# A change to a kernel

A Trainium2 kernel in raw Bass for eight cores. Each change is traced through the code before it is run; then its result is given, and at the end why.

## The inputs

From the reference program:

~~~python
kernel_name = 'mk_seq_postln_d1_jaxref_r4_5ff36b'
~~~

The reference program's inputs, by name, type and shape, before any split over the cores:

~~~text
L0_attn_x: float32 [8, 512, 256]
L0_attn_W_disp: float32 [256, 256]
L0_attn_W_val: float32 [256, 256]
L0_attn_rel_pos_emb: float32 [64, 16]
L0_attn_strain_fused_w: float32 [32, 16]
L0_attn_strain_fused_b: float32 [32]
L0_attn_pos_proj_w: float32 [16, 16]
L0_attn_bond_out_w: float32 [1, 16]
L0_attn_damage_out_w: float32 [1, 16]
L0_attn_damage_out_b: float32 [1]
L0_attn_c_proj_w: float32 [256, 256]
L0_ffn_W1: float32 [1024, 256]
L0_ffn_b1: float32 [1024]
L0_ffn_W2: float32 [256, 1024]
L0_ffn_b2: float32 [256]
~~~

## The kernel

This version passes the check below. Parts that the changes do not touch are left out, as marked.

~~~python
import concourse.bass as bass
from concourse import mybir
from concourse.alu_op_type import AluOpType as ALU
from contextlib import ExitStack
ACT = mybir.ActivationFunctionType
AX_X = mybir.AxisListType.X
F32 = mybir.dt.float32
BF16 = mybir.dt.bfloat16
CORES = 8
P = 128
T, C = 512, 256
NH, HS, BD = 16, 16, 16
W = 64
FF = 4 * C
EPS = 1e-5
FEAT = 2 * BD
UW = P // FEAT
HG = 4
HPG = NH // HG
CC = C // P
TB = T // P
UNITS = W // UW
GRP = 4
ROUNDS = UNITS // GRP
RW = UW * GRP
KB = T // W
BAND = 2 * W
VW = HS + 1
PARTS = 2
SLOTH = NH // PARTS
ROW = NH * BAND
FC = FF // P
QUAD = 32
MASKED = -1e30
SLOTS = 7
WARM = 8
LEAD = 5
ALL = TB * UNITS
OUT_AT = (4, 4, 8, 8, 0, 12, 8, 12, 16, 12, 4, 0, -4, 40, 64, 76)
TURN_AT = (4, 20, 12, 16, 0, 20, 28, 24, 24, 20, 16, 12, 20, 48, 52, 56)
TANH_AT = (32, 28, 20, 16, 16, 44, 40, 40, 36, 28, 28, 24, 100, 140, 132, 120)
COMBINE_AT = (36, 28, 20, 16, 28, 40, 36, 32, 36, 28, 24, 20, 92, 96, 100, 112)
MASK_AT = (36, 32, 20, 16)
MAX_AT = (24, 32, 24, 140)
EARLY_MAX_AT = (356,)
EXP_AT = (36, 48, 40, 124)
BAND_AT = ((44, 52, 52, 180), (56, 56, 56, 192), (60, 64, 60, 204), (68, 68, 68, 216))
COPY_AT = ((48, 56, 92, 188), (56, 60, 92, 220), (60, 64, 96, 236), (68, 68, 112, 244))
WEIGH_AT = ((52, 64, 60, 208), (64, 68, 64, 212), (68, 72, 84, 248), (72, 72, 88, 252))
ATTN_AT = (72, 72, 132, 268)
TURN_ATTN_AT = (80, 80, 116, 276)
ATTN_OUT_AT = (76, 76, 160, 272)
PROJECT_AT = (80, 80, 120, 280)
STATS_AT = (80, 80, 196, 308)
RSTD_AT = (84, 80, 168, 240)
NORM_AT = (84, 84, 216, 316)
TOKENS_AT = (88, 92, 208, 304)
TOKENS_OUT_AT = (92, 88, 248, 328)
HIDDEN_AT = ((96, 104, 224, 312), (96, 108, 228, 320), (100, 108, 232, 324), (104, 108, 236, 336))
GELU_AT = ((108, 104, 264, 352), (116, 108, 296, 356))
FEED_AT = ((104, 108, 240, 340), (112, 108, 260, 348))
FEED_STATS_AT = (116, 140, 288, 332)
FEED_RSTD_AT = (124, 136, 220, 344)
RESULT_AT = (124, 140, 324, 360)
LAST = 364
BEAT = 4
FILL_AT = (296, 316, 328, 336, 344, 348, 360, 380, 384, 392, 404, 484, 512, 520, 540, 544, 548, 552, 556, 560)
FILL = 2
EARLY_ATTN_AT = (524,)
LATE_TURN_AT = (528, 584)
DISP_AT = (12, 16, 20)
DISP_OUT_AT = (16, 20, 24)
FEAT_AT = (8, 16, 24, 32)
FEAT_OUT_AT = (8, 20, 28, 40)
FEAT_PARTS = ((1, 2), (2, 4))
VALUES_AT = (36, 52, 68, 92)
VALUES_OUT_AT = (44, 64, 72, 112)
ABS_AT = (8, 12, 16, 16)
TOTAL_AT = (20,)
TOTAL_OUT_AT = (20,)
TERN_AT = (44, 80, 92, 108)
PAIR = 2
NP = HPG // PAIR
CHUNKS = HG + 2
CARRIED = tuple(range(TB))
DVE_HEADS = 9
POOL_HEADS = NH - DVE_HEADS
CHUNK_ORDER = (("past", 2), ("past", 3), ("past", 0), ("now", 3), ("past", 1), ("now", 2))
def chunk_on_act(k):
    return k % 2 == 1
def first_token(b, wbase):
    return max(0, W - UW - wbase) if b == 0 else 0
def unit_offset(g):
    u = g % UNITS
    return RW * (u // GRP) + UW * (GRP - 1 - u % GRP)
def post_ln_block(nc, xT, x_rows, dispT, strain_pack, diag_pack, small_pack, bias_rows, val_proj, w1T, w2T, out):
    feat = nc.dram_tensor("features", (FEAT, NH, T), F32, kind="Internal").ap()
    scratch = nc.dram_tensor("band_scratch", (2, P, NH * BAND), F32, kind="Internal").ap()
    with ExitStack() as ctx:
        def sb(name, *shape, dtype=F32):
            return ctx.enter_context(nc.sbuf_tensor(name, list(shape), dtype))
        def sem(name):
            return ctx.enter_context(nc.semaphore(name))
        ring = sb("ring", P, SLOTS, NH, P)
        shift = sb("shift", P, NP, UW - 1 + T)
        past = sb("past", P, NH, W + T)
        now0 = sb("now0", P, POOL_HEADS, P)
        now = sb("now", P, POOL_HEADS, T - P)
        xp = sb("xp", P, CC, W + T)
        xt = sb("xt", P, TB, C)
        lg_sb = sb("lg_sb", P, 2, UW * P)
        th = sb("th", P, 2, PARTS, RW * SLOTH)
        E_ = sb("E_", P, 2, PARTS, W * SLOTH)
        mx_early = sb("mx_early", P, PARTS, SLOTH)
        band = sb("band", P, PARTS, BAND, SLOTH)
        pt_sb = sb("pt_sb", P, 2, HPG, P)
        V1 = sb("V1", P, KB, NH, VW)
        rden = sb("rden", P, NH)
        o_sb = sb("o_sb", P, C)
        oT_sb = sb("oT_sb", P, CC, P)
        x1T = sb("x1T", P, CC, P)
        hT = sb("hT", P, FC, P)
        stats = sb("stats", P, 2 * TB, 6)
        mv = sb("mv", P, 2 * TB, 2)
        ve = sb("ve", P, 2 * TB)
        rstd = sb("rstd", P, 2 * TB)
        minus_half = sb("minus_half", P, 1)
        group_w = sb("group_w", P, PAIR, UW, FEAT)
        diag_w = sb("diag_w", P, PAIR, HG, FEAT)
        small = sb("small", P, GRP * 32 + 2 + FEAT + W)
        vp = sb("vp", P, 2, CC, C)
        w1 = sb("w1", P, CC, FF)
        w2 = sb("w2", P, FC, C)
        biases = sb("biases", QUAD, P + C)
        bias_part = sb("bias_part", QUAD, P + C, dtype=BF16)
        bias_parts = sb("bias_parts", 3 * QUAD, P + C, dtype=BF16)
        chunk_row = sb("chunk_row", 3 * QUAD, FC, dtype=BF16)
        ones_bf = sb("ones_bf", 3 * QUAD, P, dtype=BF16)
        ident = sb("ident", P, P)
        ones = sb("ones", P, P)
        mask = sb("mask", P, W)
        posb = sb("posb", P, UNITS)
        half_bias = sb("half_bias", P, 1)
        tern = sb("tern", P, 10)
        wlog = small[:, 0:GRP * 32].rearrange("p (s n) -> p s n", s=GRP)
        sbias = small[:, GRP * 32:GRP * 32 + 1]
        dbias = small[:, GRP * 32 + 1:GRP * 32 + 2]
        ppw = small[0:BD, GRP * 32 + 2:GRP * 32 + 2 + FEAT]
        rel = small[0:BD, GRP * 32 + 2 + FEAT:GRP * 32 + 2 + FEAT + W]
        feat_sb = band[:].rearrange("p a s h -> p (a s h)").rearrange("p (g n) -> p g n", g=HPG)
        wtmp = hT[:].rearrange("p f t -> p (f t)")
        wd = pt_sb[:, 0, :, :].rearrange("p h t -> p (h t)").rearrange("p (c n) -> p c n", c=CC)
        wv, cp = vp[:, 0, :, :], vp[:, 1, :, :]
        def ps(name):
            return ctx.enter_context(nc.psum_tensor(name, [P, 512], F32))
        lg_ps = [ps("lg_ps0"), ps("lg_ps1")]
        lt_ps = ps("lt_ps")
        now_ps = ctx.enter_context(nc.psum_tensor("now_ps", [P, 3 * HPG, P], F32))
        turn_ps, sum_ps = ps("turn_ps"), ps("sum_ps")
        disp_in, small_in, x_in, rest_in, rows_in = sem("disp_in"), sem("small_in"), sem("x_in"), sem("rest_in"), sem("rows_in")
        vp_in, w_in, xt_in = sem("vp_in"), [sem("w1_in"), sem("w2_in")], sem("xt_in")
        zeros_done, pool_made, ident_made = sem("zeros_done"), sem("pool_made"), sem("ident_made")
        parts_made = sem("parts_made")
        group_in, diag_zero, diag_in = sem("group_in"), sem("diag_zero"), sem("diag_in")
        pos_full, pos_made, half_bias_made = sem("pos_full"), sem("pos_made"), sem("half_bias_made")
        tern_sum, tern_tot, tern_step, tern_done = sem("tern_sum"), sem("tern_tot"), sem("tern_step"), sem("tern_done")
        scratch_zero = sem("scratch_zero")
        disp_full, disp_evac = sem("disp_full"), sem("disp_evac")
        now_full = sem("now_full")
        past_full, chunk_act, chunk_dve = sem("past_full"), sem("chunk_act"), sem("chunk_dve")
        late_evac = sem("late_evac")
        feat_full, feat_evac = sem("feat_full"), sem("feat_evac")
        feat_out = sem("feat_out")
        past_in = {first: sem(f"past_in{first}") for first, _ in FEAT_PARTS}
        now_in = {first: sem(f"now_in{first}") for first, _ in FEAT_PARTS}
        diff_dve, diff_pool = sem("diff_dve"), sem("diff_pool")
        gelu_done, slot_used = sem("gelu_done"), sem("slot_used")
        lg_evac, lt_full = sem("lg_evac"), sem("lt_full")
        tanh_done, logit_done = sem("tanh_done"), sem("logit_done")
        masked = sem("masked")
        max_step, max_done, sub_done, exp_done = sem("max_step"), sem("max_done"), sem("sub_done"), sem("exp_done")
        skew_out = [[sem(f"skew_out{i}_{j}") for j in range(2)] for i in range(2)]
        band_in = [sem(f"band_in{i}") for i in range(PARTS)]
        pt_full, pt_evac, pv_done = sem("pt_full"), sem("pt_evac"), sem("pv_done")
        den_done, o_norm = sem("den_done"), sem("o_norm")
        v_full, v_evac = sem("v_full"), sem("v_evac")
        ot_full, ot_evac, cp_full = sem("ot_full"), sem("ot_evac"), sem("cp_full")
        sum_done, stat_done, aggr_done = sem("sum_done"), sem("stat_done"), sem("aggr_done")
        ve_done, rstd_done, norm_done = sem("ve_done"), sem("rstd_done"), sem("norm_done")
        xt_full, xt_evac = sem("xt_full"), sem("xt_evac")
        h_full, h_gelu = sem("h_full"), sem("h_gelu")
        f2_full = sem("f2_full")
        stored = sem("stored")
        def wait(eng, s, n):
            if n > 0:
                eng.wait_ge(s, n)
        def due(step, at):
            return [b for b in range(TB) if step == BEAT * UNITS * (b + 1) + at[b]]
        def rounds_due(step, at):
            return [r for r in range(len(at)) if step == BEAT * GRP * (r + 1) + at[r]]
        def listed(step, at):
            return [n for n in range(len(at)) if step == at[n]]
        past_bank = (lg_ps[0], lg_ps[1], lt_ps, turn_ps)
        def chunk_bank(k):
            kind, hg = CHUNK_ORDER[k]
            if kind == "past":
                return past_bank[hg][:].rearrange("p (h t) -> p h t", h=HPG)
            return sum_ps[:].rearrange("p (h t) -> p h t", h=HPG) if hg == HG - 1 else now_ps[:, DVE_HEADS:3 * HPG, :]
        def chunk_made(k):
            return (past_full if CHUNK_ORDER[k][0] == "past" else now_full), 1
        def chunk_home(k):
            kind, hg = CHUNK_ORDER[k]
            if kind == "past":
                return past[:, HPG * hg:HPG * (hg + 1), W:W + P]
            first = max(HPG * hg, DVE_HEADS) - DVE_HEADS
            return now0[:, first:HPG * (hg + 1) - DVE_HEADS, :]
        def head_parts(b):
            return (slice(0, 1), slice(1, 2)) if b == TB - 1 else (slice(0, PARTS),)
        mx, mx_last = (now_ps[:, DVE_HEADS + 1, NH * n:NH * (n + 1)].rearrange("p (a s) -> p a s", a=PARTS)
                       for n in range(2))
        def by_head(b, first, last):
            return E_[:, b % 2, :, SLOTH * first:SLOTH * last].rearrange("p a (w s) -> p a s w", s=SLOTH)
        def maxima(b, parts):
            n = parts.stop - parts.start
            return mx[:, parts, :].unsqueeze(3).to_broadcast([P, n, SLOTH, W]).rearrange("p a s w -> p a w s")
        def by_offset(b, parts):
            return E_[:, b % 2, parts, :].rearrange("p a (w s) -> p a w s", s=SLOTH)
        def logits_of(y):
            return lt_ps[:, RW * NH * y:RW * NH * (y + 1)].rearrange("p (a n) -> p a n", a=PARTS)
        def feature_tokens(b):
            return (P - UW if b == 0 else b * P), (b + 1) * P
        def band_bank(b, n):
            if b == TB - 1:
                return now_ps[:, HPG * (n % 2):HPG * (n % 2 + 1), :].rearrange("p h t -> p (h t)")
            return turn_ps[:]
        def spare_bank():
            return now_ps[:, 2 * HPG:3 * HPG, :].rearrange("p h t -> p (h t)")
        def weigh_bank(b, n):
            if b == TB - 1:
                return lt_ps[:] if n < HG - 1 else spare_bank()
            return sum_ps[:]
        def turned_bank(b, c):
            return now_ps[:, 0, :] if b == TB - 1 and c else turn_ps[:, c * P:(c + 1) * P]
        def paired(bank):
            return bank.rearrange("p (r n t) -> p r n t", r=PAIR, n=NP)
        def output_head(g, m):
            row, group = divmod(g, PAIR)
            return NH // 2 * group + HPG * (m // PAIR) + PAIR * (m % PAIR) + row
        def hidden_bank(b, n):
            if b == TB - 1:
                return lg_ps[1][:] if n == 0 else spare_bank()
            return (sum_ps, turn_ps)[n][:]
        def chunks_out(eng, n):
            on_act = sum(chunk_on_act(k) for k in range(n))
            wait(eng, chunk_act, on_act)
            wait(eng, chunk_dve, n - on_act)
        def chunks_ready(eng):
            chunks_out(eng, CHUNKS)
        def pool_chunks_ready(eng):
            on_act = [k for k in range(CHUNKS) if chunk_on_act(k)]
            eng.wait_ge(chunk_act, len(on_act))
            eng.wait_ge(chunk_dve, 1)
        def features_ready(eng, b):
            if b == 0:
                chunks_ready(eng)
            else:
                for first, last in FEAT_PARTS:
                    if first <= b:
                        eng.wait_ge(past_in[first], 16 * UW)
                        eng.wait_ge(now_in[first], 16 * UW)
        def weight_half(n, part):
            v = (w1[:].rearrange("p a b -> p (a b)"), w2[:].rearrange("p a b -> p (a b)"))[n]
            return v[:, part * FC * P:(part + 1) * FC * P]
        def skewed(b, part, half):
            dst = bass.AP(tensor=scratch.tensor, offset=((b % 2) * P + half * W) * ROW + (part * BAND + 1) * SLOTH,
                          ap=[[ROW + SLOTH, W], [1, W * SLOTH]])
            return dst, E_[half * W:(half + 1) * W, b % 2, part, :]
        units = range(0, BEAT * ALL, BEAT)
        STEPS = BEAT * ALL + LAST + 1
        block = ctx.enter_context(nc.Block())
        @block.sync
        def _(sp):
# ... lines 283 to 291 left out
            for hg in range(HG):
                sp.dma_start(diag_w[QUAD * hg:QUAD * (hg + 1), :, hg, :],
                             diag_pack[0:QUAD, 0:PAIR * FEAT].rearrange("p (r f) -> p r f", r=PAIR)).then_inc(diag_in, 16)
            sp.dma_start(w1[:], w1T.rearrange("(c p) n -> p c n", p=P)).then_inc(w_in[0], 16)
            sp.dma_start(w2[:], w2T.rearrange("(c p) n -> p c n", p=P)).then_inc(w_in[1], 16)
            sp.dma_start(vp[:], val_proj.rearrange("a (c p) n -> p a c n", p=P)).then_inc(vp_in, 16)
            sp.dma_start(xt[:], x_rows.rearrange("(n p) c -> p n c", p=P)).then_inc(xt_in, 16)
            def skew(b, part):
                sp.wait_ge(exp_done, 2 * b + part + 1)
                for half in range(1 if b == TB - 1 else 2):
                    sp.dma_start(*skewed(b, part, half)).then_inc(skew_out[b % 2][part], 16)
            def load_bands(b):
                for part in range(PARTS):
                    sp.wait_ge(skew_out[b % 2][part], 32 * (b // 2 + 1))
                    wait(sp, pt_full, HG * (b - 1) + 2 * part + 2 if b else 0)
                    sp.dma_start(band[:, part, :, :].rearrange("p s h -> p (s h)"),
                                 scratch[b % 2, :, part * BAND * SLOTH:(part + 1) * BAND * SLOTH]).then_inc(band_in[part], 16)
            def store(b):
                sp.wait_ge(norm_done, 2 * b + 2)
                sp.dma_start(out[b * P:(b + 1) * P, :], xt[:, b, :]).then_inc(stored, 16)
# ... lines 312 to 330 left out
            for b in range(TB):
                if b >= 2:
                    for part in range(PARTS):
                        sp.wait_ge(band_in[part], 16 * (b - 1))
                for part in range(2):
                    skew(b, part)
                load_bands(b)
                if b >= 1:
                    store(b - 1)
            store(TB - 1)
            sp.wait_ge(stored, 16 * TB)
        @block.scalar
        def _(act):
            def gelu(g):
                b, lo = g // UNITS, first_token(g // UNITS, unit_offset(g))
                v = ring[:, g % SLOTS, :, lo:P]
                u = unit_offset(g) // UW
                act.wait_ge(diff_dve, g + 1)
                act.wait_ge(diff_pool, g + 1)
                nc.scalar.activation(v, v, ACT.Gelu, bias=posb[:, u:u + 1]).then_inc(gelu_done, 1)
            def chunk_out(k):
                act.wait_ge(*chunk_made(k))
                nc.scalar.copy(chunk_home(k), chunk_bank(k)).then_inc(chunk_act, 1)
            def damage_tanh(r):
                act.wait_ge(lt_full, r + 1)
                wait(act, logit_done, r - 1)
                nc.scalar.activation(th[:, r % 2, :, :], logits_of(1), ACT.Tanh, bias=half_bias[:], scale=0.5).then_inc(tanh_done, 1)
            def exponentials(b):
                for parts in head_parts(b):
                    act.wait_ge(sub_done, 2 * b + parts.stop)
                    e = E_[:, b % 2, parts, :].rearrange("p a n -> p (a n)")
                    nc.scalar.activation(e, e, ACT.Exp).then_inc(exp_done, parts.stop - parts.start)
                    if b == TB - 1:
                        act.wait_ge(exp_done, 2 * b + parts.stop)
                        act.dma_start(*skewed(b, parts.start, 1)).then_inc(skew_out[b % 2][parts.start], 16)
            def hidden_gelu(b, n):
                act.wait_ge(h_full, 2 * b + n + 1)
                wait(act, f2_full, b)
                nc.scalar.activation(hT[:, 4 * n:4 * n + 4, :].rearrange("p f t -> p (f t)"), hidden_bank(b, n),
                                     ACT.Gelu).then_inc(h_gelu, 1)
            def late_turn(n):
                if n == 0:
                    act.wait_ge(ot_full, TB + 1)
                    act.wait_ge(cp_full, TB - 1)
                else:
                    act.wait_ge(xt_full, TB + 1)
                    act.wait_ge(h_full, 2 * (TB - 1))
                nc.scalar.copy((oT_sb, x1T)[n][:, 1, :], turned_bank(TB - 1, 1)).then_inc(late_evac, 1)
            def weight_size(n, part):
                act.wait_ge(w_in[n], 16)
                wait(act, tern_sum, 2 * n + part)
                nc.scalar.activation(wtmp, weight_half(n, part), ACT.Abs,
                                     accum_out=tern[:, 2 * n + part:2 * n + part + 1]).then_inc(tern_sum, 1)
            act.dma_start(wd, dispT.rearrange("(c p) n -> p c n", p=P)).then_inc(disp_in, 16)
            act.wait_ge(zeros_done, 1)
            nc.scalar.activation(half_bias[:], past[:, 0, 0:1], ACT.Gelu).then_inc(half_bias_made, 1)
            for k in range(CHUNKS):
                if chunk_on_act(k):
                    chunk_out(k)
            act.wait_ge(small_in, 16)
            act.wait_ge(half_bias_made, 1)
            nc.scalar.mul(half_bias[:], dbias, 0.5).then_inc(half_bias_made, 1)
            act.wait_ge(half_bias_made, 2)
            act.wait_ge(pos_made, 1)
            for step in range(STEPS):
                if step in units:
                    gelu(step // BEAT)
                for n in listed(step, ABS_AT):
                    weight_size(n // 2, n % 2)
                for r in rounds_due(step, TANH_AT):
                    damage_tanh(r)
                for b in due(step, EXP_AT):
                    exponentials(b)
                for n in listed(step, LATE_TURN_AT):
                    late_turn(n)
                for n in range(2):
                    for b in due(step, GELU_AT[n]):
                        hidden_gelu(b, n)
        def now_at(b, first, last):
            if b == 0:
                return now0[:, first - DVE_HEADS:last - DVE_HEADS, :]
            return now[:, first - DVE_HEADS:last - DVE_HEADS, (b - 1) * P:b * P]
        def strain_operands(g, first, last, nows):
            b, wbase = g // UNITS, unit_offset(g)
            lo = first_token(b, wbase)
            at = W + b * P + wbase - (W - UW)
            return ring[:, g % SLOTS, first:last, lo:P], past[:, first:last, at + lo:at + P], nows[:, :, lo:P]
        @block.gpsimd
        def _(pool):
            nc.gpsimd.memset(ones[:], 1.0).then_inc(pool_made, 1)
            pool.wait_ge(pool_made, 1)
            nc.gpsimd.affine_select(out=ident[:], in_=ones[:], pattern=[[-1, P]], compare_op=ALU.is_equal, fill=0.0,
                                    base=0, channel_multiplier=1).then_inc(ident_made, 1)
            nc.gpsimd.memset(diag_w[:], 0.0).then_inc(diag_zero, 1)
            nc.gpsimd.memset(mask[:], 0.0).then_inc(pool_made, 1)
            pool.wait_ge(pool_made, 2)
            nc.gpsimd.affine_select(out=mask[:], in_=mask[:], pattern=[[1, W]], compare_op=ALU.is_ge, fill=MASKED,
                                    base=1 - W, channel_multiplier=1).then_inc(pool_made, 1)
            nc.gpsimd.memset(V1[:, :, :, HS:VW], 1.0).then_inc(pool_made, 1)
            nc.gpsimd.memset(minus_half[:], -0.5).then_inc(pool_made, 1)
            pool.wait_ge(pool_made, 5)
            pool.wait_ge(ident_made, 1)
            for n in range(3):
                nc.gpsimd.tensor_copy(chunk_row[QUAD * n:QUAD * (n + 1), :],
                                      ident[QUAD * n:QUAD * (n + 1), QUAD * n:QUAD * n + FC]).then_inc(pool_made, 1)
                pool.wait_ge(pool_made, 6 + n)
            nc.gpsimd.memset(ones_bf[:], 1.0).then_inc(pool_made, 1)
            pool.wait_ge(pool_made, 9)
            def bias_pieces(n):
                part = (bias_parts[0:QUAD, :], bias_part[:], bias_parts[2 * QUAD:3 * QUAD, :])[n]
                if n == 0:
                    pool.wait_ge(rows_in, 16)
                nc.gpsimd.tensor_copy(part, biases[:]).then_inc(parts_made, 1)
                pool.wait_ge(parts_made, (1, 3, 6)[n])
                if n == 1:
                    nc.gpsimd.tensor_copy(bias_parts[QUAD:2 * QUAD, :], part).then_inc(parts_made, 1)
                    pool.wait_ge(parts_made, 4)
                if n < 2:
                    nc.gpsimd.tensor_tensor(biases[:], biases[:], part, ALU.subtract).then_inc(parts_made, 1)
                    pool.wait_ge(parts_made, (2, 5)[n])
            def strain(g):
                b = g // UNITS
                if b == 0:
                    pool_chunks_ready(pool)
                else:
                    features_ready(pool, b)
                wait(pool, slot_used, g - SLOTS + 1)
                to, before, at = strain_operands(g, DVE_HEADS, NH, now_at(b, DVE_HEADS, NH))
                nc.gpsimd.tensor_tensor(to, before, at, ALU.subtract).then_inc(diff_pool, 1)
            def mask_round(q):
                pool.wait_ge(logit_done, q + 1)
                e = by_offset(0, slice(0, PARTS))[:, :, RW * q:RW * (q + 1), :]
                off = mask[:, RW * q:RW * (q + 1)].unsqueeze(1).unsqueeze(3).to_broadcast([P, PARTS, RW, SLOTH])
                nc.gpsimd.tensor_tensor(e, e, off, ALU.add).then_inc(masked, 1)
            def rstd_of(k):
                pool.wait_ge(ve_done, k + 1)
                nc.gpsimd.tensor_tensor(rstd[:, k:k + 1], ve[:, k:k + 1], minus_half[:], ALU.pow).then_inc(rstd_done, 1)
            for n in range(3):
                bias_pieces(n)
            for g in range(LEAD):
                strain(g)
            for step in range(STEPS):
                for r in rounds_due(step, MASK_AT):
                    mask_round(r)
                for b in due(step, RSTD_AT):
                    rstd_of(2 * b)
                for b in due(step, FEED_RSTD_AT):
                    rstd_of(2 * b + 1)
                if step in units and step // BEAT + LEAD < ALL:
                    strain(step // BEAT + LEAD)
        @block.vector
        def _(dve):
            nc.vector.memset(past[:, :, 0:W], 0.0).then_inc(zeros_done, 1)
            nc.vector.memset(shift[:, :, 0:UW - 1], 0.0)
            nc.vector.memset(xp[:, :, 0:W], 0.0)
            nc.vector.memset(E_[:, 1, :, :], 0.0).then_inc(zeros_done, 1)
            def chunk_out(k):
                dve.wait_ge(*chunk_made(k))
                nc.vector.tensor_copy(chunk_home(k), chunk_bank(k)).then_inc(chunk_dve, 1)
            def features_out(b):
                dve.wait_ge(feat_full, b + 1)
                first, last = feature_tokens(b)
                nc.vector.tensor_copy(feat_sb[:, :, first:last],
                                      turn_ps[:, 0:HPG * (last - first)].rearrange("p (h t) -> p h t", h=HPG)).then_inc(feat_evac, 1)
            def logits_out(r):
                dve.wait_ge(slot_used, GRP * (r + 1))
                wait(dve, lt_full, r - 1)
                nc.vector.tensor_copy(lg_sb[:, r % 2, :], lg_ps[r % 2][:]).then_inc(lg_evac, 1)
            def strain(g):
                b = g // UNITS
                features_ready(dve, b)
                wait(dve, slot_used, g - SLOTS + 1)
                dve.wait_ge(now_full, b + 1)
                to, before, at = strain_operands(g, 0, DVE_HEADS, now_ps[:, 0:DVE_HEADS, :])
                nc.vector.tensor_tensor(to, before, at, ALU.subtract).then_inc(diff_dve, 1)
            def ternary_total():
                dve.wait_ge(tern_tot, 1)
                size = lt_ps[:, 8:10]
                nc.vector.tensor_reduce(size, lt_ps[:, 0:4].rearrange("p (n a) -> p n a", n=2), AX_X, ALU.add).then_inc(tern_step, 1)
                dve.wait_ge(tern_step, 1)
                nc.vector.tensor_scalar(size, size, 1.0 / (FF * C), 1e-8, ALU.mult, ALU.max).then_inc(tern_step, 1)
                dve.wait_ge(tern_step, 2)
                nc.vector.tensor_scalar(tern[:, 6:8], size, 0.5, None, ALU.mult).then_inc(tern_step, 1)
                nc.vector.tensor_scalar(tern[:, 8:10], size, -0.5, None, ALU.mult).then_inc(tern_step, 1)
                dve.wait_ge(tern_step, 4)
            def ternary(n, part):
                below = turn_ps[:]
                if n == part == 0:
                    dve.wait_ge(feat_evac, TB)
                for i in range(2):
                    v, done = weight_half(n, part)[:, 512 * i:512 * (i + 1)], 2 * (2 * n + part) + i
                    wait(dve, tern_done, done)
                    nc.vector.tensor_scalar(below, v, tern[:, 8 + n:9 + n], None, ALU.is_lt).then_inc(tern_step, 1)
                    dve.wait_ge(tern_step, 5 + done)
                    nc.vector.scalar_tensor_tensor(out=v, in0=v, scalar=tern[:, 6 + n:7 + n], in1=below,
                                                   op0=ALU.is_gt, op1=ALU.subtract).then_inc(tern_done, 1)
            def values_out(n):
                dve.wait_ge(v_full, n + 1)
                nc.vector.tensor_copy(V1[:, 2 * n:2 * n + 2, :, 0:HS].rearrange("p k h d -> p (k h) d"),
                                      sum_ps[:].rearrange("p (k d) -> p k d", d=HS)).then_inc(v_evac, 1)
            def combine(r):
                b, q = divmod(r, ROUNDS)
                dve.wait_ge(tanh_done, r + 1)
                if q == 0 and b == 1:
                    dve.wait_ge(scratch_zero, 64)
                if q == 0 and b >= 2:
                    for part in range(2):
                        dve.wait_ge(skew_out[b % 2][part], 32 * (b // 2))
                nc.vector.scalar_tensor_tensor(
                    out=E_[:, b % 2, :, RW * SLOTH * q:RW * SLOTH * (q + 1)], in0=th[:, r % 2, :, :], scalar=-5.0,
                    in1=logits_of(0), op0=ALU.mult, op1=ALU.add).then_inc(logit_done, 1)
            def maximum(b):
                if b == 0:
                    dve.wait_ge(masked, ROUNDS)
                else:
                    dve.wait_ge(logit_done, ROUNDS * (b + 1))
                nc.vector.tensor_reduce(mx[:], by_head(b, 0, W), AX_X, ALU.max).then_inc(max_done, 1)
            def early_maximum():
                dve.wait_ge(logit_done, ALL // GRP - 1)
                nc.vector.tensor_reduce(mx_early[:], by_head(TB - 1, 0, W - RW), AX_X, ALU.max).then_inc(max_step, 1)
            def last_maximum():
                dve.wait_ge(logit_done, ALL // GRP)
                nc.vector.tensor_reduce(mx_last[:], by_head(TB - 1, W - RW, W), AX_X, ALU.max).then_inc(max_step, 1)
                dve.wait_ge(max_step, 2)
                nc.vector.tensor_tensor(mx[:], mx_early[:], mx_last[:], ALU.max).then_inc(max_done, 1)
            def less_maximum(b, parts):
                dve.wait_ge(max_done, b + 1)
                e = by_offset(b, parts)
                nc.vector.tensor_tensor(e, e, maxima(b, parts), ALU.subtract).then_inc(sub_done, parts.stop - parts.start)
            def band_turned(b, n):
                dve.wait_ge(pt_full, HG * b + n + 1)
                wait(dve, pv_done, HG * b + n - 1)
                nc.vector.tensor_copy(pt_sb[:, n % 2, :, :].rearrange("p h t -> p (h t)"),
                                      band_bank(b, n)).then_inc(pt_evac, 1)
            def attention_rows(b, bank, heads, done):
                o = bank[:, 0:NH * VW].rearrange("p (g h d) -> p g h d", g=2, d=VW)[:, :, heads, :]
                r = rden[:].rearrange("p (g h) -> p g h", g=2)[:, :, heads]
                nc.vector.reciprocal(r, o[:, :, :, HS]).then_inc(den_done, 1)
                dve.wait_ge(den_done, done)
                wait(dve, ot_full, b)
                return nc.vector.tensor_tensor(o_sb[:].rearrange("p (g h d) -> p g h d", g=2, d=HS)[:, :, heads, :], o[:, :, :, 0:HS],
                                               r.unsqueeze(3).to_broadcast([P, 2, heads.stop - heads.start, HS]), ALU.mult)
            def early_attention():
                dve.wait_ge(pv_done, HG * TB - 1)
                attention_rows(TB - 1, weigh_bank(TB - 1, 0), slice(0, NH // 2 - 2), TB)
            def attention_out(b):
                dve.wait_ge(pv_done, HG * (b + 1))
                if b == TB - 1:
                    attention_rows(b, weigh_bank(b, HG - 1), slice(NH // 2 - 2, NH // 2), TB + 1).then_inc(o_norm, 1)
                    return
                o = weigh_bank(b, 0)[:, 0:NH * VW].rearrange("p (h d) -> p h d", d=VW)
                nc.vector.reciprocal(rden[:], o[:, :, HS]).then_inc(den_done, 1)
                dve.wait_ge(den_done, b + 1)
                wait(dve, ot_full, b)
                nc.vector.tensor_tensor(o_sb[:].rearrange("p (h d) -> p h d", d=HS), o[:, :, 0:HS],
                                        rden[:].unsqueeze(2).to_broadcast([P, NH, HS]), ALU.mult).then_inc(o_norm, 1)
            def attention_turned(b):
                dve.wait_ge(ot_full, b + 1)
                wait(dve, cp_full, b)
                if b == TB - 1:
                    nc.vector.tensor_copy(oT_sb[:, 0, :], turned_bank(b, 0)).then_inc(ot_evac, 1)
                    return
                nc.vector.tensor_copy(oT_sb[:].rearrange("p c t -> p (c t)"), turn_ps[:, 0:C]).then_inc(ot_evac, 1)
            def sum_and_stats(k):
# ... lines 595 to 598 left out
                else:
                    dve.wait_ge(cp_full, b + 1)
                    dve.wait_ge(xt_in, 16)
                if b not in CARRIED:
                    nc.vector.tensor_tensor(row, row, xt[:, b, :], ALU.add).then_inc(sum_done, 1)
                    dve.wait_ge(sum_done, k + 1)
                nc.vector.bn_stats(stats[:, k, :], row).then_inc(stat_done, 1)
                dve.wait_ge(stat_done, k + 1)
                nc.vector.bn_aggr(mv[:, k, :], stats[:, k, :]).then_inc(aggr_done, 1)
                dve.wait_ge(aggr_done, k + 1)
                nc.vector.tensor_scalar(ve[:, k:k + 1], mv[:, k, 1:2], EPS, None, ALU.add).then_inc(ve_done, 1)
            def normalise(k):
                dve.wait_ge(rstd_done, k + 1)
                nc.vector.tensor_scalar(xt[:, k // 2, :], sum_ps[:, 0:C], mv[:, k, 0:1], rstd[:, k:k + 1], ALU.subtract, ALU.mult).then_inc(norm_done, 1)
            def tokens_turned(b):
                dve.wait_ge(xt_full, b + 1)
                wait(dve, h_full, 2 * b)
                if b == TB - 1:
                    nc.vector.tensor_copy(x1T[:, 0, :], turned_bank(b, 0)).then_inc(xt_evac, 1)
                    return
                nc.vector.tensor_copy(x1T[:].rearrange("p c t -> p (c t)"), turn_ps[:, 0:C]).then_inc(xt_evac, 1)
            def displacements(b):
                dve.wait_ge(disp_full, b + 1)
                nc.vector.tensor_copy(shift[:, :, UW - 1 + b * P:UW - 1 + (b + 1) * P],
                                      sum_ps[:, 0:NP * P].rearrange("p (n t) -> p n t", n=NP)).then_inc(disp_evac, 1)
            displacements(0)
            for k in range(CHUNKS):
                if not chunk_on_act(k):
                    chunk_out(k)
            strain(0)
            dve.wait_ge(pos_full, 1)
            dve.wait_ge(small_in, 16)
            nc.vector.tensor_scalar(posb[:], lg_ps[0][:, 0:UNITS], sbias, None, ALU.add).then_inc(pos_made, 1)
            dve.wait_ge(pos_made, 1)
            nc.vector.memset(lg_ps[0][:], 0.0)
            dve.wait_ge(chunk_dve, CHUNKS // 2)
            nc.vector.memset(lg_ps[1][:], 0.0).then_inc(zeros_done, 1)
            for g in range(1, LEAD):
                strain(g)
            for step in range(STEPS):
                for r in rounds_due(step, OUT_AT):
                    logits_out(r)
                for b in listed(step, FEAT_OUT_AT):
                    features_out(b)
                for b in listed(step, DISP_OUT_AT):
                    displacements(b + 1)
                for n in listed(step, VALUES_OUT_AT):
                    values_out(n)
                for _ in listed(step, TOTAL_OUT_AT):
                    ternary_total()
                for n in listed(step, TERN_AT):
                    ternary(n // 2, n % 2)
                for r in rounds_due(step, COMBINE_AT):
                    combine(r)
                for b in due(step, MAX_AT):
                    if b == TB - 1:
                        last_maximum()
                    else:
                        maximum(b)
                    for parts in head_parts(b):
                        less_maximum(b, parts)
                for _ in listed(step, EARLY_MAX_AT):
                    early_maximum()
                for n in range(HG):
                    for b in due(step, COPY_AT[n]):
                        band_turned(b, n)
                for _ in listed(step, EARLY_ATTN_AT):
                    early_attention()
                for b in due(step, ATTN_AT):
                    attention_out(b)
                for b in due(step, ATTN_OUT_AT):
                    attention_turned(b)
                for b in due(step, STATS_AT):
                    sum_and_stats(2 * b)
                for b in due(step, NORM_AT):
                    normalise(2 * b)
                for b in due(step, TOKENS_OUT_AT):
                    tokens_turned(b)
                for b in due(step, FEED_STATS_AT):
                    sum_and_stats(2 * b + 1)
                for b in due(step, RESULT_AT):
                    normalise(2 * b + 1)
                if step in units and step // BEAT + LEAD < ALL:
                    strain(step // BEAT + LEAD)
        @block.tensor
        def _(pe):
            def displacement(b):
                if b == 1:
                    pe.wait_ge(rest_in, 16)
                    chunks_ready(pe)
                wait(pe, disp_evac, b)
                for n in range(NP):
                    for c in range(CC):
                        ins = nc.tensor.matmul(sum_ps[:, n * P:(n + 1) * P], wd[:, c, n * P:(n + 1) * P],
                                               xp[:, c, W + b * P:W + (b + 1) * P], start=(c == 0), stop=(c == CC - 1))
                ins.then_inc(disp_full, 1)
            def features(b):
                if b == 0:
                    pe.wait_ge(diag_in, 16 * HG)
                pe.wait_ge(disp_evac, b + 1)
                wait(pe, feat_evac, b)
                first, last = feature_tokens(b)
                for r in range(PAIR):
                    ins = nc.tensor.matmul(paired(turn_ps[:, 0:HPG * (last - first)])[:, r, :, :],
                                           diag_w[:, r, :, :].rearrange("p g f -> p (g f)"),
                                           shift[:, :, UW - 1 + first:UW - 1 + last], start=True, stop=True)
                ins.then_inc(feat_full, 1)
            def now_rows(hg, r, bank, b):
                rows = slice(QUAD * hg, QUAD * (hg + 1))
                return nc.tensor.matmul(paired(bank)[:, r, :, :], group_w[rows, r, :, :].rearrange("p o f -> p (o f)"),
                                        shift[rows, :, UW - 1 + b * P:UW - 1 + (b + 1) * P], start=True, stop=True)
            def now_bank(hg):
                return sum_ps[:] if hg == HG - 1 else now_ps[:, HPG * hg:HPG * (hg + 1), :].rearrange("p h t -> p (h t)")
            def project_now(b):
                pe.wait_ge(disp_evac, b + 1)
                wait(pe, diff_dve, UNITS * b)
                for r in range(PAIR):
                    for hg in range(HG if b == 0 else HG - 1):
                        ins = now_rows(hg, r, now_bank(hg), b)
                ins.then_inc(now_full, 1)
            def project_past():
                for r in range(PAIR):
                    for o in range(UW):
                        for hg in range(HG):
                            rows = slice(QUAD * hg, QUAD * (hg + 1))
                            ins = nc.tensor.matmul(paired(past_bank[hg][FEAT * o:FEAT * (o + 1), :])[:, r, :, :],
                                                   group_w[rows, r, 0, :], shift[rows, :, o:P + o], start=True, stop=True)
                ins.then_inc(past_full, 1)
            def unit_logits(g):
                b, r, wbase = g // UNITS, g // GRP, unit_offset(g)
                lo, s = first_token(b, wbase), GRP - 1 - g % GRP
                pe.wait_ge(gelu_done, g + 1)
                if g % GRP == 0:
                    wait(pe, lg_evac, r - 1)
                for hg in range(HG):
                    ins = nc.tensor.matmul(
                        lg_ps[r % 2][32 * hg:32 * hg + 32, :].rearrange("p (h t) -> p h t", h=HPG)[:, :, lo:P],
                        wlog[:, s, :], ring[:, g % SLOTS, HPG * hg:HPG * (hg + 1), lo:P],
                        start=(g % GRP == 0), stop=(g % GRP == GRP - 1))
                ins.then_inc(slot_used, 1)
            def turn_logits(r):
                pe.wait_ge(lg_evac, r + 1)
                if r == 0:
                    pe.wait_ge(tern_step, 4)
                wait(pe, logit_done, r)
                for h in range(HPG):
                    to = lt_ps[:].rearrange("p (y a w j g) -> p a j g y w", y=2, a=PARTS, w=RW, j=2)
                    ins = nc.tensor.transpose(to[:, h // 2, h % 2, :, :, :],
                                              lg_sb[:, r % 2, h * P:(h + 1) * P], ident[:])
                ins.then_inc(lt_full, 1)
            def ternary_sum():
                pe.wait_ge(tern_sum, 4)
                nc.tensor.matmul(lt_ps[:, 0:4], ones[:], tern[:, 0:4], start=True, stop=True).then_inc(tern_tot, 1)
            def values(n):
                if n == 0:
                    pe.wait_ge(vp_in, 16)
                    pe.wait_ge(disp_evac, TB)
                wait(pe, v_evac, n)
                for i in range(2):
                    kb = 2 * n + i
                    for c in range(CC):
                        ins = nc.tensor.matmul(sum_ps[:, i * C:(i + 1) * C], xp[:, c, W * kb:W * kb + P],
                                               wv[:, c, :], start=(c == 0), stop=(c == CC - 1))
                ins.then_inc(v_full, 1)
            def turn_band(b, n):
                pe.wait_ge(band_in[n // 2], 16 * (b + 1))
                if b == TB - 1:
                    pe.wait_ge(diff_dve, ALL)
                    wait(pe, pt_evac, HG * b + n - 1 if n >= 2 else 0)
                elif n:
                    pe.wait_ge(pt_evac, HG * b + n)
                else:
                    pe.wait_ge(tern_done, 8)
                    wait(pe, h_gelu, 2 * b)
                for h in range(HPG):
                    ins = nc.tensor.transpose(band_bank(b, n)[:, h * P:(h + 1) * P],
                                              band[:, n // 2, :, n % 2 * HPG + h], ident[:])
                ins.then_inc(pt_full, 1)
            def weigh_values(b, n):
                pe.wait_ge(pt_evac, HG * b + n + 1)
                if n == 0:
                    pe.wait_ge(v_evac, TB)
                    if b < TB - 1:
                        wait(pe, norm_done, 2 * b)
                    else:
                        pe.wait_ge(logit_done, ALL // GRP)
                for h in range(HPG):
                    for half in range(2):
                        head = output_head(h, n)
                        ins = nc.tensor.matmul(weigh_bank(b, n)[W * half:W * (half + 1), VW * head:VW * (head + 1)],
                                               pt_sb[:, n % 2, h, W * half:W * (half + 1)],
                                               V1[:, 2 * b + half, head, :], start=True, stop=True)
                ins.then_inc(pv_done, 1)
            def turn_attention(b):
                pe.wait_ge(o_norm, b + 1)
                pe.wait_ge(pt_evac, HG * (b + 1))
                wait(pe, h_gelu, 2 * b)
                for c in range(CC):
                    ins = nc.tensor.transpose(turned_bank(b, c), o_sb[:, c * P:(c + 1) * P], ident[:])
                    if b == TB - 1 or c == CC - 1:
                        ins.then_inc(ot_full, 1)
                if b in CARRIED:
                    carry_tokens(b)
            def carry_rows(b, start):
                nc.tensor.matmul(sum_ps[:, 0:C], ident[:], xt[:, b, :], start=start, stop=False)
            def carry_tokens(b):
                if b == CARRIED[0]:
                    pe.wait_ge(xt_in, 16)
                pe.wait_ge(o_norm, b + 1)
                wait(pe, norm_done, 2 * b)
                carry_rows(b, True)
            def project_attention(b):
                pe.wait_ge(ot_evac, b + 1)
                pe.wait_ge(o_norm, b + 1)
                wait(pe, norm_done, 2 * b)
                for c in range(CC):
                    if b == TB - 1 and c:
# ... lines 816 to 822 left out
            def turn_tokens(b):
                pe.wait_ge(norm_done, 2 * b + 1)
                pe.wait_ge(ot_evac, b + 1)
                if b == TB - 1:
                    pe.wait_ge(late_evac, 1)
                for c in range(CC):
                    ins = nc.tensor.transpose(turned_bank(b, c), xt[:, b, c * P:(c + 1) * P], ident[:])
                    if b == TB - 1 or c == CC - 1:
                        ins.then_inc(xt_full, 1)
                if b == TB - 1:
                    feed_bias(b)
            def hidden_bias(b, n):
                nc.tensor.matmul(hidden_bank(b, n).rearrange("p (f t) -> p f t", f=4), bias_parts[:, 0:P],
                                 chunk_row[:, 4 * n:4 * n + 4].unsqueeze(2).to_broadcast([3 * QUAD, 4, P]),
                                 start=True, stop=False)
            def feed_bias(b):
                nc.tensor.matmul(sum_ps[:, 0:C], ones_bf[:], bias_parts[:, P:P + C], start=True, stop=False)
                if b in CARRIED:
                    carry_rows(b, False)
# ... lines 842 to 863 left out
            def feed_out(b, n):
                y = sum_ps[:, 0:C]
                pe.wait_ge(h_gelu, 2 * b + n + 1)
                if n == 0 and b < TB - 1:
                    feed_bias(b)
                for f in range(4 * n, 4 * n + 4):
                    ins = nc.tensor.matmul(y, hT[:, f, :], w2[:, f, :], start=False, stop=(f == FC - 1))
                if n:
                    ins.then_inc(f2_full, 1)
            def keep_warm(n):
                if n == 0:
                    pe.wait_ge(lg_evac, ALL // GRP - 1)
                for _ in range(FILL):
                    nc.tensor.matmul(lg_ps[0][:, 0:P], ones[:], ident[:], start=True, stop=True)
            pe.wait_ge(pool_made, 1)
            for n in range(WARM):
                nc.tensor.matmul(lt_ps[:, 0:P], ones[:], ones[:], start=True, stop=True)
            pe.wait_ge(x_in, 16)
            pe.wait_ge(disp_in, 16)
# ... lines 883 to 890 left out
            for i in range(UW):
                ins = nc.tensor.matmul(lg_ps[0][FEAT * i:FEAT * (i + 1), 0:UNITS], ppw,
                                       rel.rearrange("p (u i) -> p i u", i=UW)[:, i, :], start=True, stop=True)
            ins.then_inc(pos_full, 1)
            pe.wait_ge(zeros_done, 3)
            pe.wait_ge(pool_made, 5)
            pe.wait_ge(ident_made, 1)
            for step in range(STEPS):
                for _ in listed(step, TOTAL_AT):
                    ternary_sum()
                for b in listed(step, FEAT_AT):
                    features(b)
                for b in listed(step, DISP_AT):
                    displacement(b + 1)
                for n in listed(step, VALUES_AT):
                    values(n)
                for r in rounds_due(step, TURN_AT):
# ... lines 908 to 925 left out
                if step in units:
# ... lines 927 to 929 left out
                    unit_logits(g)
                for n in listed(step, FILL_AT):
                    keep_warm(n)
def kernel(**inputs):
# ... lines 934 to 970 left out
    args = [nc.dram_tensor(n, v.shape, F32, kind="ExternalInput").ap() for n, v in maps[0].items()]
    result = nc.dram_tensor("result", (T, C), F32, kind="ExternalOutput").ap()
# ... lines 973 to 976 left out
~~~

## The check

Each version is built for the chip and then run in the instruction-level simulator with its race detector on. The run must end, and the outputs must be finite and agree with the reference within bounds. A version can fail by a data race, a semaphore race, a deadlock, NaN or inf, wrong values, a read of memory that it has not written, or a refusal by the build. The simulator fills memory that was never written with NaN and refuses most reads of bytes that still belong to an earlier tile. The race detector takes semaphore waits and drains, with what follows from them, as order. Queue order serves between TensorE's matmuls and transposes, except in the row-tile case below; on another engine it does not order a compute instruction's write after an earlier compute instruction's read, whatever the distance. It also counts as data races, when nothing orders them, two engines on one PSUM bank and 32-partition quadrant, reads included; two matmuls from different row tiles of one tiling mode into one bank and quadrant; and two Pool instructions in which different Q7 cores both read or both write the same 16 partitions, the cores being counted from each operand's start partition. A wait on an engine's compute instruction covers its earlier compute instructions. Most reads of SBUF or PSUM bytes last written under another tensor's name are refused, padding included.

## Change 1, to the kernel above

~~~diff
--- before.py
+++ after.py
@@ -75,9 +75,9 @@
 FEAT_PARTS = ((1, 2), (2, 4))
 VALUES_AT = (36, 52, 68, 92)
 VALUES_OUT_AT = (44, 64, 72, 112)
-ABS_AT = (8, 12, 16, 16)
-TOTAL_AT = (20,)
-TOTAL_OUT_AT = (20,)
+ABS_AT = (8, 12, 16, 20)
+TOTAL_AT = (24,)
+TOTAL_OUT_AT = (24,)
 TERN_AT = (44, 80, 92, 108)
 PAIR = 2
 NP = HPG // PAIR
@@ -148,7 +148,6 @@
         ppw = small[0:BD, GRP * 32 + 2:GRP * 32 + 2 + FEAT]
         rel = small[0:BD, GRP * 32 + 2 + FEAT:GRP * 32 + 2 + FEAT + W]
         feat_sb = band[:].rearrange("p a s h -> p (a s h)").rearrange("p (g n) -> p g n", g=HPG)
-        wtmp = hT[:].rearrange("p f t -> p (f t)")
         wd = pt_sb[:, 0, :, :].rearrange("p h t -> p (h t)").rearrange("p (c n) -> p c n", c=CC)
         wv, cp = vp[:, 0, :, :], vp[:, 1, :, :]
         def ps(name):
@@ -376,11 +375,6 @@
                     act.wait_ge(xt_full, TB + 1)
                     act.wait_ge(h_full, 2 * (TB - 1))
                 nc.scalar.copy((oT_sb, x1T)[n][:, 1, :], turned_bank(TB - 1, 1)).then_inc(late_evac, 1)
-            def weight_size(n, part):
-                act.wait_ge(w_in[n], 16)
-                wait(act, tern_sum, 2 * n + part)
-                nc.scalar.activation(wtmp, weight_half(n, part), ACT.Abs,
-                                     accum_out=tern[:, 2 * n + part:2 * n + part + 1]).then_inc(tern_sum, 1)
             act.dma_start(wd, dispT.rearrange("(c p) n -> p c n", p=P)).then_inc(disp_in, 16)
             act.wait_ge(zeros_done, 1)
             nc.scalar.activation(half_bias[:], past[:, 0, 0:1], ACT.Gelu).then_inc(half_bias_made, 1)
@@ -395,8 +389,6 @@
             for step in range(STEPS):
                 if step in units:
                     gelu(step // BEAT)
-                for n in listed(step, ABS_AT):
-                    weight_size(n // 2, n % 2)
                 for r in rounds_due(step, TANH_AT):
                     damage_tanh(r)
                 for b in due(step, EXP_AT):
@@ -503,6 +495,10 @@
                 dve.wait_ge(now_full, b + 1)
                 to, before, at = strain_operands(g, 0, DVE_HEADS, now_ps[:, 0:DVE_HEADS, :])
                 nc.vector.tensor_tensor(to, before, at, ALU.subtract).then_inc(diff_dve, 1)
+            def weight_size(n, part):
+                dve.wait_ge(w_in[n], 16)
+                nc.vector.tensor_reduce(tern[:, 2 * n + part:2 * n + part + 1], weight_half(n, part), AX_X, ALU.add,
+                                        apply_absolute_value=True).then_inc(tern_sum, 1)
             def ternary_total():
                 dve.wait_ge(tern_tot, 1)
                 size = lt_ps[:, 8:10]
@@ -644,6 +640,8 @@
                     displacements(b + 1)
                 for n in listed(step, VALUES_OUT_AT):
                     values_out(n)
+                for n in listed(step, ABS_AT):
+                    weight_size(n // 2, n % 2)
                 for _ in listed(step, TOTAL_OUT_AT):
                     ternary_total()
                 for n in listed(step, TERN_AT):
~~~

### Trace

1. The diff, hunk by hunk.
 - Constants: `ABS_AT` goes from (8, 12, 16, 16) to (8, 12, 16, 20). `TOTAL_AT` and `TOTAL_OUT_AT` go from (20,) to (24,). These are steps of the TensorE, VectorE and (formerly) ScalarE loops.
 - `wtmp`, a view of `hT`, is removed.
 - ScalarE's `weight_size` goes, with its waits on `w_in[n]` and `tern_sum` and its increment of `tern_sum`.
 - ScalarE's loop over `ABS_AT` goes.
 - VectorE gains `weight_size`: it waits on `w_in[n]`, runs a `tensor_reduce` from `weight_half(n, part)` into one column of `tern`, and increments `tern_sum`.
 - VectorE's loop calls it after `values_out` and before `ternary_total`.

2. Operands of the new reduce. `weight_half` gives `v[:, part * FC * P:(part + 1) * FC * P]`, with FC = 8, so [128, 1024] fp32 in SBUF. `w1` is [128, 2, 1024] and `w2` is [128, 8, 256], each 2048 per partition, so parts 0 and 1 cover it exactly. The output is a [128, 1] fp32 column of `tern`. The reduction is along the free axis, which the Trainium skill (VectorE: DVE Perf Modes) gives as the axis this engine can reduce. Accumulation is in fp32. The skill does not describe the `apply_absolute_value` argument; nothing printed speaks against it.

3. Who writes the bytes read? `w1` and `w2` come from the sync DMAs that increment `w_in[0]` and `w_in[1]` by 16, and `dve.wait_ge(w_in[n], 16)` covers each. Later rewriting of the weights by `ternary` is on VectorE at steps 44 and up. Is that write ordered after the reduce's read? `ternary` follows `ternary_total`, which waits on `tern_tot`; TensorE raises that only after `pe.wait_ge(tern_sum, 4)`, which covers all four reduces. That closes it, provided the chain runs at all.

4. The `tern` columns. Columns 0 to 3 have one writer each and are disjoint. The reader is `ternary_sum`, `nc.tensor.matmul(lt_ps[:, 0:4], ones[:], tern[:, 0:4], ...)`, behind `tern_sum` >= 4. The removed `wait(act, tern_sum, ...)` guarded reuse of `wtmp`, and no scratch is left to guard. The only incrementer of `tern_sum` is now VectorE, with four increments in queue order, so the count 4 is unambiguous.

5. The removal of `wtmp`. `hT` is then written first by `hidden_gelu` and read by `feed_out` behind `h_gelu`. No printed reader used the bytes of `wtmp`. Closed.

6. Can VectorE reach its four reduces? At step 8 it runs `weight_size(0, 0)`, at 12 (0, 1), at 16 (1, 0), at 20 (1, 1). Its own waits before step 20's reduce: `logits_out(0)`, due at 4·4·1 + `OUT_AT[0]` = 16 + 4 = 20, needs `slot_used` >= 4, which TensorE gives at its step 12 with unit 3. `features_out(1)` at step 20 needs `feat_full` >= 2, from `features(1)` at TensorE step 16. `displacements(2)` at step 20 needs `disp_full` >= 3, from `displacement(2)` at TensorE step 16. So all four reduces can be issued, and `tern_sum` can reach 4.

7. Where does TensorE consume it? `for _ in listed(step, TOTAL_AT): ternary_sum()` is now in step 24. The result in `lt_ps[:, 0:4]` raises `tern_tot` to 1. VectorE's `ternary_total`, also in step 24, waits `dve.wait_ge(tern_tot, 1)` and then raises `tern_step` four times: reduce, scale, and the two tensor_scalars that write `tern[:, 6:8]` and `tern[:, 8:10]`.

8. Who else waits for `tern_step`? `turn_logits` has:
 `if r == 0: pe.wait_ge(tern_step, 4)`.
 It protects the sums in `lt_ps`, which the transposes overwrite. Question: at which step does `turn_logits(0)` run? TensorE's loop has `for r in rounds_due(step, TURN_AT):`, and `rounds_due` picks r with `step == BEAT * GRP * (r + 1) + at[r]`. With BEAT = 4, GRP = 4, `TURN_AT[0]` = 4, that is 16 + 4 = 20. The loop's body falls in a hidden range, lines 908 to 925; `TURN_AT` is used in no other printed line, and `turn_logits` is the function indexed by that round.

9. The old order, to check the constant. With `TOTAL_AT = (20,)`, step 20 ran `ternary_sum` first, since its loop heads the step, and `turn_logits(0)` after it. VectorE ran `ternary_total` in its step 20 and raised `tern_step` to 4, so the wait was met. The old numbers agree with this reading: 20 was the latest step that put the sum before the turn.

10. The new order by hand, TensorE. Step 16: `features(1)`, `displacement(2)`, unit 4. Step 20: no `ternary_sum`; `displacement(3)`; then `turn_logits(0)`: `lg_evac` >= 1 comes from VectorE's `logits_out(0)` in step 20, which is reachable. Then `pe.wait_ge(tern_step, 4)`. At this moment `tern_step` is 0.

11. Can anything raise `tern_step` to 4 now? Its incrementers are `ternary_total` and `ternary`, both VectorE. `ternary(0, 0)` is at step 44, behind `ternary_total` in the same queue. `ternary_total` is blocked on `tern_tot`, whose sole incrementer is `ternary_sum` in TensorE's step 24, behind the blocked wait in step 20. TensorE waits for VectorE, VectorE for TensorE; neither queue can pass its own wait, so the cycle is closed on every schedule.

12. Remaining places. ScalarE at step 48 (16 + 32) would need `lt_full` >= 1 and stops as well. GpSimd's strains stop when slots are no longer released. VectorE's new reduces touch only SBUF, so no PSUM bank is shared in a new way before the stop. No earlier memory fault appears in steps 2 to 5.

13. Forecast. The only certain fault is the cycle: `turn_logits(0)` in step 20 waits for `tern_step` 4, which needs the sum now placed in step 24. A build refusal of the absolute-value argument is a lesser possibility. The forecast is a deadlock.

Verdict before the run: it deadlocks (chance of passing: 3 in 100).

### Result

The version deadlocked.

~~~text
DeadlockException: Deadlock detected!
simulate(): machine quiescent with 38 timeline(s) still parked — deadlock:
  core 0 I-1686: parked on SemWait { wait: SyncWait { sync_type: semaphore, id: 121, ant_name: Some("tern_step"), wait_mode: sem_ge_imm, wait_value: Some(4), wait_reg: None }, receive_overhead_ns: 29 }
  core 0 I-210: parked on SemWait { wait: SyncWait { sync_type: semaphore, id: 138, ant_name: Some("diff_dve"), wait_mode: sem_ge_imm, wait_value: Some(12), wait_reg: None }, receive_overhead_ns: 4 }
  core 0 I-536: parked on SemWait { wait: SyncWait { sync_type: semaphore, id: 141, ant_name: Some("slot_used"), wait_mode: sem_ge_imm, wait_value: Some(6), wait_reg: None }, receive_overhead_ns: 35 }
[cut]
~~~

## Trying a fix

Steps 8 to 11 found it. `tern_step` 4 is `turn_logits(0)` on TensorE; `diff_dve` 12 is `gelu(11)`, starved behind VectorE's `ternary_total`; `slot_used` 6 is GpSimd's `strain(12)`, as unit 5 never ran. The message is cut. `TOTAL_AT` must return to 20.

~~~diff
--- before.py
+++ after.py
@@ -77,6 +77,6 @@
 VALUES_OUT_AT = (44, 64, 72, 112)
 ABS_AT = (8, 12, 16, 20)
-TOTAL_AT = (24,)
-TOTAL_OUT_AT = (24,)
+TOTAL_AT = (20,)
+TOTAL_OUT_AT = (20,)
 TERN_AT = (44, 80, 92, 108)
 PAIR = 2
~~~

TensorE now sums before the turn in step 20. The fourth VectorE reduce precedes `ternary_total` there, and its queue needs only `slot_used` 4, `feat_full` 2 and `disp_full` 3, all given by TensorE through step 16. So no cycle remains. The four reduces stay on VectorE. The main risks are hidden lines and the first use of the absolute-value sums, whose rounding could move a weight across its ternary threshold. Chance of passing: 90 in 100.

The patched version passed the check.

The run confirms that the patch cures the deadlock, with all four reduces still on VectorE; the patched version was not run on a chip. It gives up only the later step of the sum. "`TOTAL_AT` must return to 20" is too strong: a first `TURN_AT` entry of 24 would likely also put the turn behind the sum. "needs only" leaves out `w_in`, which the sync queue's DMAs raise. That the turn runs in step 20 rests on left-out lines.

## Why change 1 failed

A queue cannot pass its own semaphore wait; the rule comes from the code, where waits and work share one program order. Before the change `ternary_sum` headed the same TensorE step as the first turn, so the sum always came before the wait. A chip would hang too (not run); the Trainium skill's page on hangs lists unsatisfiable waits as a cause.

The trace in hindsight. Steps 8 to 11 decided it, above all the arithmetic 16 + 4 = 20 against 24. Step 8 rested on a hidden call of `turn_logits`; the parked wait on `tern_step` 4 supports it.

One side remark in step 12 is false: "ScalarE at step 48 (16 + 32) would need `lt_full` >= 1 and stops as well". ScalarE stops earlier, at step 44: `gelu(11)` needs `diff_dve` 12, and VectorE reaches only 11.

The doubt about `apply_absolute_value` in steps 2 and 13 is settled for this check: the failing version reached the simulator, and the patched version keeps that reduce and passed with its values within bounds.

To carry over. When a producer is moved to a later step of an unrolled schedule, compute the step of every wait on what it leads to, and check that none stands earlier in the producer's own queue, or ahead of work that the producer itself waits for.
